# A change to a kernel

A Trainium2 kernel in Tile. Each change is traced through the code before it is run; then its result is given, and at the end why.

## The inputs

From the reference program:

~~~python
kernel_name = 'mk_seq_preln_d1_jaxref_r8_09df77'
_drawn_inputs = setup_inputs
def setup_inputs(seed: int=0):
    np.random.seed(seed)
    _w = jnp.asarray
    def _L0_attn_setup():
        import jax, jax.numpy as jnp
        import numpy as np
        HIDDEN = 512
        HEADS = 32
        D_K = HIDDEN // HEADS
        key = jax.random.key(seed)
        ks = jax.random.split(key, 5)
        scale = 1.0 / np.sqrt(HIDDEN)
        x = jax.random.normal(ks[0], (2, 256, HIDDEN), dtype=jnp.float32)
        w_q = jax.random.uniform(ks[1], (HIDDEN, HIDDEN), jnp.float32, -scale, scale)
        w_k = jax.random.uniform(ks[2], (HIDDEN, HIDDEN), jnp.float32, -scale, scale)
        w_v = jax.random.uniform(ks[3], (HIDDEN, HIDDEN), jnp.float32, -scale, scale)
        w_o = jax.random.uniform(ks[4], (HIDDEN, HIDDEN), jnp.float32, -scale, scale)
        return {'x': x, 'w_q': w_q, 'w_k': w_k, 'w_v': w_v, 'w_o': w_o}
    _L0_attn_in = _L0_attn_setup()
    def _L0_ffn_setup():
        import jax, jax.numpy as jnp
        import numpy as np
        import math
        SQRT7 = math.sqrt(7.0)
        EPS = 1e-05
        def int4_quant(x):
            beta = jnp.mean(jnp.abs(x), axis=-1, keepdims=True)
            x_q = jnp.clip(jnp.round(x * SQRT7 / (beta + EPS)), -8, 7)
            return x_q * (beta * SQRT7) / SQRT7
        def int8_quant(x):
            gamma = jnp.max(jnp.abs(x), axis=-1, keepdims=True)
            x_q = jnp.clip(jnp.round(x * 127.0 / (gamma + EPS)), -128, 127)
            return x_q * gamma / 127.0
        def bitlinear(x, w, scale):
            w_mean = jnp.mean(jnp.abs(w))
            w_q = jnp.clip(jnp.round(w / (w_mean + EPS)), -1.0, 1.0)
            w_eff = w_q * w_mean * scale
            return jnp.einsum('...i,oi->...o', x, w_eff)
        key = jax.random.key(seed)
        ks = jax.random.split(key, 4)
        H, I = (512, 1376)
        B, S = (2, 256)
        x = jax.random.normal(ks[0], (B, S, H), dtype=jnp.float32)
        w_gate = jax.random.uniform(ks[1], (I, H), jnp.float32, -1.0, 1.0) / np.sqrt(H)
        w_up = jax.random.uniform(ks[2], (I, H), jnp.float32, -1.0, 1.0) / np.sqrt(H)
        w_down = jax.random.uniform(ks[3], (H, I), jnp.float32, -1.0, 1.0) / np.sqrt(I)
        ones = jnp.ones((1,), jnp.float32)
        return {'x': x, 'w_gate': w_gate, 'w_up': w_up, 'w_down': w_down, 's_gate': ones, 's_up': ones, 's_down': ones}
    _L0_ffn_in = _L0_ffn_setup()
    _d = {'L0_attn_x': _L0_attn_in['x'], 'L0_attn_w_q': _L0_attn_in['w_q'], 'L0_attn_w_k': _L0_attn_in['w_k'], 'L0_attn_w_v': _L0_attn_in['w_v'], 'L0_attn_w_o': _L0_attn_in['w_o'], 'L0_ffn_w_gate': _L0_ffn_in['w_gate'], 'L0_ffn_w_up': _L0_ffn_in['w_up'], 'L0_ffn_w_down': _L0_ffn_in['w_down'], 'L0_ffn_s_gate': _L0_ffn_in['s_gate'], 'L0_ffn_s_up': _L0_ffn_in['s_up'], 'L0_ffn_s_down': _L0_ffn_in['s_down']}
    _x0 = _d['L0_attn_x']
    _d['L0_attn_x'] = jax.random.normal(jax.random.fold_in(jax.random.key(seed), 1), (2, 1024, 512), dtype=_x0.dtype)
    del _x0
    return _d
def setup_inputs(seed=0):
    import zlib
    import numpy as np
    out = dict(_drawn_inputs(seed))
    spreads = {}
    factors = {}
    for name, (base, spread) in spreads.items():
        noise = np.random.default_rng([zlib.crc32(name.encode()), seed]).standard_normal(out[name].shape)
        drawn = base * np.exp(spread * noise) if base else spread * noise
        out[name] = jnp.asarray(drawn.astype(out[name].dtype))
    for name, factor in factors.items():
        out[name] = (out[name] * factor).astype(out[name].dtype)
    return out
~~~

## The kernel

This version passes the check below. Parts that the changes do not touch are left out, as marked.

~~~python
import math
from collections import deque
from contextlib import ExitStack
import concourse.bass as bass
import concourse.tile as tile
from concourse import mybir
from concourse._compat import with_exitstack
from concourse.masks import make_identity
F32 = mybir.dt.float32
F32R = mybir.dt.float32r
BF16 = mybir.dt.bfloat16
FP8 = mybir.dt.float8e4
I32 = mybir.dt.int32
AF = mybir.ActivationFunctionType
ALU = mybir.AluOpType
AX = mybir.AxisListType
PSUM = bass.MemoryType.PSUM
DRAM = bass.MemoryType.DRAM
P = 128
SQRT7 = math.sqrt(7.0)
EPS = 1e-5
MAGIC = 1.5 * 2.0**23
RSQRT_SEED = 0x5F3759DF
SWAP16 = list(range(16, 32)) + list(range(16))
class Fillers:
    URGENT = 16
    WIDTH = {"proj": 4, "norm": 2, "ffn": 10, "back": 99}
    def __init__(self):
        self.now = self.slot = 0
        self.tasks = {kind: [] for kind in self.WIDTH}
        self.done = set()
        self.scores = 0
        self.held = []
        self.kind = "o"
    def add(self, name, gen, after=(), kind="proj", due=1e9):
        self.tasks[kind].append(
            {
                "name": name, "gen": gen, "after": set(after), "wake": 0, "take": False, "kind": "",
                "short": False, "due": due, "list": kind, "begun": False,
            }
        )
        self.tasks[kind].sort(key=lambda t: t["due"])
    def _bank(self):
        self.held = [x for x in self.held if x[1] is None or x[1] > self.now]
        kinds = [k for k, _ in self.held]
        if "o" not in kinds:
            return "o"
        return "s" if kinds.count("s") < self.scores else ""
    def _ready(self, task):
        if task["wake"] > self.now or not task["after"] <= self.done:
            return False
        return not task["take"] or self._bank()
    def _step(self, task):
        task["begun"] = True
        if task["take"]:
            task["take"] = False
            task["kind"] = self.kind = self._bank()
            self.held.append((task["kind"], None))
        try:
            what = next(task["gen"])
        except StopIteration:
            self.tasks[task["list"]].remove(task)
            self.done.add(task["name"])
            return 0.0
        if what[0] == "pe":
            return what[1]
        if what[0] == "gap":
            task["wake"] = self.now + what[1]
        elif what[0] == "take":
            task["take"] = True
            task["short"] = len(what) > 1
        else:
            task["short"] = False
            self.held.remove((task["kind"], None))
            self.held.append((task["kind"], self.now + 1))
        return 0.0
    def _candidates(self):
        proj, norm, ffn = (self.tasks[k][: self.WIDTH[k]] for k in ("proj", "norm", "ffn"))
        urgent = [t for t in proj if t["due"] - self.slot < self.URGENT]
        return urgent + norm + ffn + proj[len(urgent) :]
    def urgent(self):
        return any(t["due"] - self.slot < self.URGENT for t in self.tasks["proj"])
    def left(self):
        return any(self.tasks.values())
    def _back(self):
        for task in list(self.tasks["back"]):
            if self._ready(task):
                self._step(task)
        for kind in ("proj", "norm"):
            for task in self.tasks[kind][: self.WIDTH[kind]]:
                if not task["begun"] and self._ready(task):
                    self._step(task)
    def run(self, budget, short=False):
        self._back()
        while budget > 0:
            task = next((t for t in self._candidates() if self._ready(t) and t["short"] >= short), None)
            if task is None:
                break
            budget -= self._step(task)
        self.now += 1
        return budget
    def turn(self):
        self._back()
        for task in self._candidates():
            while task in self.tasks[task["list"]] and self._ready(task):
                if self._step(task):
                    break
        self.now += 1
    def ensure(self, *names):
        start = self.now
        while not set(names) <= self.done:
            self.run(1e9)
            assert self.now - start < 400, names
@with_exitstack
def kernel_body(
    ctx: ExitStack,
    tc: tile.TileContext,
    x: bass.AP,
    wqT: bass.AP,
    wkT: bass.AP,
    wvT: bass.AP,
    woT: bass.AP,
    wgT: bass.AP,
# ... lines 124 to 129 left out
):
    nc = tc.nc
    ctx.enter_context(tc.manual_schedule())
    B, S, H = x.shape
    I = wgT.shape[1]
    NT = S // P
    KC = H // P
    NG = H // P
    QB = 512
    NQ = S // QB
    TQ = QB // P
    FC = (I + P - 1) // P
    SCALE = 0.25
    LEAD = 2
    const = ctx.enter_context(tc.tile_pool(name="const", bufs=1))
    sb = ctx.enter_context(tc.tile_pool(name="sb", bufs=1))
    sp = ctx.enter_context(tc.tile_pool(name="sp", bufs=3))
    dram = ctx.enter_context(tc.tile_pool(name="dram", bufs=1, space=DRAM))
    ps_s = ctx.enter_context(tc.tile_pool(name="ps_s", bufs=3, space=PSUM))
    ps_a = ctx.enter_context(tc.tile_pool(name="ps_a", bufs=1, space=PSUM))
    ps_o = ctx.enter_context(tc.tile_pool(name="ps_o", bufs=1, space=PSUM))
    fill = Fillers()
    eye = sb.tile([P, 512], F32, tag="tmp", name="eye", bufs=3)[:, :P]
    make_identity(nc, eye)
    identb = const.tile([P, P], BF16, name="identb")
    nc.vector.tensor_copy(identb, eye)
    identr = const.tile([P, P], F32R, name="identr")
    nc.vector.tensor_copy(identr, eye)
    ident = identr.bitcast(F32)
    onesr = const.tile([P, P], F32R, name="onesr")
# ... lines 160 to 162 left out
    lowrow = const.tile([P, 1], F32, name="lowrow")
# ... lines 164 to 166 left out
    second = const.tile([P, 1], I32, name="second")
# ... lines 168 to 170 left out
    negmagic = const.tile([P, 1], F32, name="negmagic")
    nc.vector.memset(negmagic, -MAGIC)
    mcols = [const.tile([P, TQ, P], F32R, name=f"mcols{k}") for k in range(2)]
    vst = [const.tile([P, 2, 4, 4, 32], F32, name=f"vst{k}") for k in range(1)]
# ... lines 175 to 180 left out
    wscale = [const.tile([P, 1], F32, name=f"wscale{m}") for m in range(3)]
    wg = const.tile([P, KC, I], FP8, name="wg")
    wu = const.tile([P, KC, I], FP8, name="wu")
    wd = const.tile([P, FC, H], FP8, name="wd")
    def wide(name):
        return sb.tile([P, 512], F32, tag="wide", name=name, bufs=2)
    def scores_psum(name):
        return ps_s.tile([P, 2, QB], F32, tag="s", name=name)
    def spare(name, dtype=F32, cols=512):
        if fill.kind == "s":
            return ps_s.tile([P, 2 * cols], dtype, tag="s", name=name)[:, :cols]
        return ps_o.tile([P, cols], dtype, tag="o", name=name)
    def inverse_root(dst, var, k, name):
        a = sp.tile([P, k], F32, tag="ra", name=f"ra_{name}")
        t = sp.tile([P, k], F32, tag="rt", name=f"rt_{name}")
        y = sp.tile([P, k], F32, tag="ry", name=f"ry_{name}")
        nc.vector.tensor_scalar(a, var, EPS, None, ALU.add)
        nc.vector.tensor_scalar(
            t.bitcast(I32), a.bitcast(I32), 1, None, ALU.logical_shift_right
        )
        nc.vector.tensor_scalar(
            y.bitcast(I32), t.bitcast(I32), -1, RSQRT_SEED, ALU.mult, ALU.add
        )
        for i in range(3):
            nc.vector.tensor_tensor(t, y, y, ALU.mult)
            nc.vector.scalar_tensor_tensor(t, t, -0.5, a, ALU.mult, ALU.mult)
            nc.vector.scalar_tensor_tensor(dst if i == 2 else y, t, 1.5, y, ALU.add, ALU.mult)
    xnT = {}
    def norm_inputs(b, half, fast, need=()):
        tiles = range(4 * half, 4 * half + 4)
        xs = {}
        for t in tiles:
            xs[t] = sb.tile([P, H], F32, tag="x", name=f"x_{b}_{t}", bufs=4)
            nc.sync.dma_start(xs[t], x[b, t * P : (t + 1) * P, :])
        yield ("gap", 4)
        mv = sp.tile([P, 4, 2], F32, tag="mv1", name=f"mv1_{b}_{half}")
        for i, t in enumerate(tiles):
            st = sp.tile([P, 6], F32, tag="bn", name=f"bn1_{b}_{t}")
            nc.vector.bn_stats(st, xs[t])
            nc.vector.bn_aggr(mv[:, i, :], st)
            yield ("gap", 1)
        r = sp.tile([P, 4], F32, tag="rstd1", name=f"rstd1_{b}_{half}")
        inverse_root(r, mv[:, :, 1], 4, f"1_{b}_{half}")
        yield ("gap", 0)
        yield from done(need)
        xnT[b, half] = sb.tile([P, KC, QB], F32, tag=f"xnT{half}", name=f"xnT{b}_{half}")
        for i, t in enumerate(tiles):
            nc.vector.tensor_scalar(
                xs[t], xs[t], mv[:, i, 0:1], r[:, i : i + 1], ALU.subtract, ALU.mult
            )
            if not fast:
                yield ("gap", 1)
            yield ("take",)
            ps = spare(f"psx_{b}_{t}")
            for c in range(KC):
                nc.tensor.transpose(ps[:, c * P : (c + 1) * P], xs[t][:, c * P : (c + 1) * P], ident)
            nc.scalar.copy(
                xnT[b, half][:, :, i * P : (i + 1) * P], ps.rearrange("p (c t) -> p c t", c=KC)
            )
            yield ("give",)
            yield ("pe", 700.0)
    qD = {
        (b, g, h): dram.tile([2, 8 * 32, QB], F32, name=f"qD_{b}_{g}_{h}")
        for b in range(B)
        for g in range(NG)
        for h in range(NQ)
    }
    kD = {(b, g): dram.tile([8 * 32, S], F32, name=f"kD_{b}_{g}") for b in range(B) for g in range(NG)}
    vD = {
        (b, g, s): dram.tile([P, NT, P], F32, name=f"vD_{b}_{g}_{s}")
        for b in range(B)
        for g in range(NG)
        for s in range(2)
    }
    wt = {}
    def done(names):
        while not set(names) <= fill.done:
            yield ("gap", 1)
    def proj_weights(ap, g, name):
        w = sb.tile([P, KC, P], F32, tag="w", name=name, bufs=4)
        nc.sync.dma_start(
            w, ap.rearrange("(c p) e -> p c e", p=P)[:, :, g * P : (g + 1) * P]
        )
        return w
    def project_qk(b, g, which, h, have):
        if which == 1 and h == 1:
            w = wt.pop((b, g))
        else:
            w = proj_weights((wqT, wkT)[which], g, f"w{'qk'[which]}_{b}_{g}_{h}")
            if which == 1:
                wt[b, g] = w
            yield ("gap", 4)
        yield from done(have)
        yield ("take",)
        name = f"{'qk'[which]}_{b}_{g}_{h}"
        ps = spare(f"ps{name}")
        for c in range(KC):
            nc.tensor.matmul(
                ps, w[:, c, :], xnT[b, h][:, c, :], start=(c == 0), stop=(c == KC - 1)
            )
            if c < KC - 1:
                yield ("pe", 860.0)
        hi = sb.tile([P, QB], F32R, tag="hi", name=f"hi_{name}", bufs=2)
        lo = sb.tile([P, QB], F32R, tag="lo", name=f"lo_{name}", bufs=2)
        full = sb.tile([P, QB], F32, tag="full", name=f"full_{name}", bufs=1)
        nc.scalar.copy(full, ps)
        nc.gpsimd.tensor_copy(hi, full)
        nc.gpsimd.tensor_tensor(lo, full, hi.bitcast(F32), ALU.subtract)
        yield ("give",)
        yield ("pe", 860.0)
        yield ("gap", 3)
        for l, part in enumerate((hi, lo)):
            if which == 0:
                dst = qD[b, g, h][l].rearrange("(e a d) q -> a e d q", a=2, d=16)
                for a in range(2):
                    nc.sync.dma_start(dst[a], part.bitcast(F32))
            else:
                dst = kD[b, g].rearrange("(e l d) q -> l e d q", l=2, d=16)[l]
                nc.sync.dma_start(dst[:, :, h * QB : (h + 1) * QB], part.bitcast(F32))
            yield ("gap", 1)
    def doubled(w, s, name):
        d = sb.tile([P, 2, QB], F32, tag="e", name=name, bufs=4)[:, 0, :]
        d = d.rearrange("p (c r a d) -> p c r a d", c=KC, r=4, a=2)
        src = w.rearrange("p c (r s d) -> p c r s d", s=2, d=16)[:, :, :, s, :]
        for a in range(2):
            nc.gpsimd.tensor_copy(d[:, :, :, a, :], src)
        return d.rearrange("p c r a d -> p c (r a d)")
    def first_qk(n, which, h, w):
        b, hq, g, s = steps[n]
        name = f"{'qk'[which]}1_{n}_{h}"
        ps = spare(f"ps{name}")
        for c in range(KC):
            nc.tensor.matmul(
                ps, w[:, c, :], xnT[b, h][:, c, :], start=(c == 0), stop=(c == KC - 1)
            )
        if which == 0:
            qst[n] = [sb.tile([P, QB], F32R, tag="qst", name=f"qst_{n}_{l}", bufs=6) for l in range(2)]
            nc.scalar.copy(qst[n][0], ps)
            nc.vector.tensor_tensor(qst[n][1], ps, qst[n][0].bitcast(F32), ALU.subtract)
            return
        if h == 0:
            kst[n] = sb.tile([P, S], F32R, tag="kst", name=f"kst_{n}", bufs=3)
        hi = sb.tile([P, QB], F32R, tag="hi", name=f"hi_{name}", bufs=2)
        nc.scalar.copy(hi, ps)
        nc.vector.scalar_tensor_tensor(
            kst[n][:, h * QB : (h + 1) * QB], hi.bitcast(F32), lowrow, ps, ALU.mult, ALU.add
        )
    def step_k(n):
        b, _, g, s = steps[n]
        return kD[b, g].rearrange("(r s e) q -> s r e q", r=4, s=2)[s]
    def project_v(b, g, half, have):
        w = proj_weights(wvT, g, f"wv_{b}_{g}_{half}")
        yield ("gap", 4)
        yield from done(have)
        yield ("take",)
        ps = spare(f"psv_{b}_{g}_{half}")
        for i in range(4):
            for c in range(KC):
                nc.tensor.matmul(
                    ps[:, i * P : (i + 1) * P],
                    xnT[b, half][:, c, i * P : (i + 1) * P],
                    w[:, c, :],
                    start=(c == 0),
                    stop=(c == KC - 1),
                )
            if i < 3:
                yield ("pe", 940.0)
        v = vst[0]
        src = ps.rearrange("p (t r s d) -> p t r s d", t=4, r=4, s=2)
        for s in range(2):
            nc.scalar.copy(v[:, s, :, :, 16 * s : 16 * s + 16], src[:, :, :, s, :])
        for s in range(2):
            nc.gpsimd.dma_start(
                vD[b, g, s][:, 4 * half : 4 * half + 4, :],
                v[:, s].rearrange("p t r e -> p t (r e)"),
            )
        yield ("give",)
        yield ("pe", 940.0)
# ... lines 359 to 363 left out
    def load_k(n):
        kst[n] = sb.tile([P, S], F32R, tag="kst", name=f"kst_{n}", bufs=3)
        nc.sync.dma_start(kst[n].bitcast(F32), step_k(n))
    def load_q(n):
        b, h, g, s = steps[n]
        qst[n] = []
        for l in range(2):
            q = sb.tile([P, QB], F32R, tag="qst", name=f"qst_{n}_{l}", bufs=6)
            rows = qD[b, g, h][l].rearrange("(r s e) q -> s r e q", r=4, s=2)[s]
            nc.sync.dma_start(q.bitcast(F32), rows)
            qst[n].append(q)
    def load_v(n):
        b, h, g, s = steps[n]
        vt[n] = sb.tile([P, NT, 4, 32], F32, tag="v", name=f"v_{n}", bufs=2)
        nc.sync.dma_start(vt[n].rearrange("p t r e -> p (t r e)"), vD[b, g, s].rearrange("p t e -> p (t e)"))
    def max_tile(n, i, j):
        if i == 0 and n not in pm:
            pm[n] = sp.tile([P, TQ, 2, 4], F32, tag="pm", name=f"pm_{n}")
        return scores_psum(f"psm_{n}_{i}_{j}")
    def max_mm(n, i, j, ps, l):
        kh, t = divmod(i, TQ)
        for r in (2 * j, 2 * j + 1):
            rows = slice(32 * r, 32 * r + 32)
            nc.tensor.matmul(
                ps[:, r % 2, :],
                qst[n][l][rows, t * P : (t + 1) * P],
                kst[n][rows, kh * QB : (kh + 1) * QB],
                start=(l == 0),
                stop=(l == 1),
            )
    def max_reduce(n, i, j, ps):
        kh, t = divmod(i, TQ)
        nc.vector.tensor_reduce(pm[n][:, t, kh, 2 * j : 2 * j + 2], ps, AX.X, ALU.max, negate=True)
    def max_parts(n):
        m = sp.tile([P, TQ, 4], F32, tag="m", name=f"m_{n}")
        p = pm.pop(n)
        nc.vector.tensor_tensor(m, p[:, :, 0, :], p[:, :, 1, :], ALU.min)
        cols = mcols[n % 2].rearrange("p t (r c) -> p t r c", r=4)
        nc.vector.tensor_copy(cols[:, :, :, 0], m)
        nc.vector.tensor_tensor(cols[:, :, :, 1], m, cols[:, :, :, 0].bitcast(F32), ALU.subtract)
    def max_rows(n):
        ps = scores_psum(f"psn_{n}")[:, 0, :]
        for t in range(TQ):
            nc.tensor.matmul(
                ps[:, t * P : (t + 1) * P], mcols[n % 2][:, t, :], identr, start=True, stop=True
            )
        mrow[n] = sb.tile([P, QB], F32R, tag="mrow", name=f"mrow_{n}", bufs=2)
        nc.scalar.copy(mrow[n], ps)
    probs = {}
    def exp_mm(n, i, j, ps, l):
        for r in (2 * j, 2 * j + 1):
            rows = slice(32 * r, 32 * r + 32)
            if l < 2:
                left, right = kst[n][rows, i * P : (i + 1) * P], qst[n][l][rows, :]
            else:
                rows = slice(32 * r, 32 * r + 2)
                left, right = onesr[rows, :], mrow[n][rows, :]
            nc.tensor.matmul(ps[:, r % 2, :], left, right, start=(l == 0), stop=(l == 2))
    def exponentials(n, i, j, ps):
        e = sb.tile([P, 2, QB], F32, tag="e", name=f"e_{n}_{i}_{j}", bufs=4)
        nc.scalar.activation(e, ps, AF.Exp, scale=SCALE)
        probs.setdefault((n, i), {})[j] = e
# ... lines 426 to 438 left out
    acc, po, OT = {}, {}, {}
    def weigh_values(n, i):
        if i == 0:
            acc[n] = ps_a.tile([P, QB], F32, tag="a", name=f"pso_{n}")
# ... lines 443 to 451 left out
        if i == NT - 1:
            po[n] = sb.tile([P, QB], F32, tag="po", name=f"po_{n}", bufs=3)
            nc.scalar.copy(po[n], acc[n])
    def normalise(n):
        b, h, g, _ = steps[n]
        p0, p1 = po.pop(n - 1), po.pop(n)
        dD = dram.tile([4, 2, QB], F32, name=f"dD_{n}")
        rD = dram.tile([4, 2, QB], F32, name=f"rD_{n}")
# ... lines 460 to 464 left out
        den = sp.tile([P, k], F32, tag="den", name=f"den_{n}", bufs=2)
# ... lines 466 to 469 left out
        yield ("gap", 2)
        nc.sync.dma_start(bass.AP(rD.tensor, rD.offset, [[k, P], [1, k]]), den)
        yield ("gap", 3)
        rden = sb.tile([P, QB], F32, tag="rden", name=f"rden_{n}", bufs=1)
        nc.sync.dma_start(
            rden, bass.AP(rD.tensor, rD.offset, [[QB, 8], [0, 16], [1, QB]])
        )
        yield ("gap", 4)
        OT[b, h, g] = sb.tile([P, QB], F32, tag="OT", name=f"OT_{b}_{h}_{g}", bufs=5)
        nc.gpsimd.tensor_tensor(OT[b, h, g], p0, rden, ALU.mult)
    def normalise_last(n):
        b, h, g, _ = steps[n]
        p0, p1 = po.pop(n - 1), po.pop(n)
        den = sb.tile([P, QB], F32, tag="rden", name=f"den_{n}", bufs=1)
        nc.scalar.copy(den, acc.pop(n))
        ot = sb.tile([P, QB], F32, tag="OT", name=f"OT_{b}_{h}_{g}", bufs=5)
        for i in range(TQ):
            cols = slice(i * P, (i + 1) * P)
            nc.vector.copy_predicated(den[:, cols], second.to_broadcast([P, P]), p0[:, cols])
            nc.vector.copy_predicated(p0[:, cols], second.to_broadcast([P, P]), p1[:, cols])
            nc.vector.stream_shuffle(den[:, cols], den[:, cols], SWAP16)
            nc.vector.reciprocal(den[:, cols], den[:, cols])
            nc.vector.tensor_tensor(ot[:, cols], p0[:, cols], den[:, cols], ALU.mult)
        OT[b, h, g] = ot
    wo = []
    def load_wo():
        for g in range(NG):
            t = const.tile([P, H], F32, name=f"wo{g}")
            nc.sync.dma_start(t, woT[g * P : (g + 1) * P, :])
            wo.append(t)
        yield ("gap", 1)
    mats = (
        [
            (ap, [(c, n, P, min(512, I - n)) for c in range(KC) for n in range(0, I, 512)])
            for ap in (wgT, wuT)
        ]
        + [(wdT, [(c, 0, min(P, I - c * P), H) for c in range(FC)])]
    )
    wsum, whalf = {}, {}
    def load_raw(m, i, name):
        ap, parts = mats[m]
        c, n, rows, cols = parts[i]
        t = sb.tile([P, 512], F32, tag="raw", name=f"{name}{m}_{c}_{n}", bufs=4)
        nc.gpsimd.dma_start(t[:rows, :cols], ap[c * P : c * P + rows, n : n + cols])
        return t
    def weight_sums():
        for m in range(3):
            wsum[m] = const.tile([P, 12], F32, name=f"wsum{m}")
# ... lines 518 to 520 left out
        for k in range(len(todo) + 3):
            if k < len(todo):
                raw.append(load_raw(*todo[k], "raw"))
            if k >= 3:
                m, i = todo[k - 3]
                c, n, rows, cols = mats[m][1][i]
                junk = sb.tile([P, 512], BF16, tag="junk", name=f"junk{m}_{i}", bufs=1)
# ... lines 528 to 534 left out
    def weight_means():
        tot = sp.tile([P, 3], F32, tag="wtot", name="wtot")
# ... lines 537 to 539 left out
        ps = spare("pswm")
        nc.tensor.matmul(ps[:, 0:3], ones, tot, start=True, stop=True)
        mean = sp.tile([P, 3], F32, tag="wmean", name="wmean")
# ... lines 543 to 547 left out
        h = const.tile([P, 3, 2], F32, name="whalf")
# ... lines 549 to 551 left out
    def weight_quant(m):
# ... lines 553 to 556 left out
        for i, (c, n, rows, cols) in enumerate(parts):
            if i + 2 < len(parts):
                raw.append(load_raw(m, i + 2, "raws"))
            w = raw.popleft()[:rows, :cols]
            low = sb.tile([P, 512], BF16, tag="low", name=f"low{m}_{i}", bufs=2)[:rows, :cols]
            nc.gpsimd.tensor_scalar(low, w, h[:rows, m, 1:2], None, ALU.is_lt)
            yield ("gap", 1)
            nc.vector.scalar_tensor_tensor(
                (wg, wu, wd)[m][:rows, c, n : n + cols], w, h[:rows, m, 0:1], low, ALU.is_gt, ALU.subtract,
                saturate=False,
            )
            yield ("gap", 1)
    x2, stat = {}, {}
    def until(*what):
        while any(order >= 0 and f"{stage}_{order}" not in fill.done for stage, order in what):
            yield ("gap", 1)
    def output_proj(b, h, tiles):
        k = f"{b}_{h}_{tiles[0]}"
        w = len(tiles)
        xr = {}
        def residual(i):
            t = h * TQ + i
            xr[i] = wide(f"xr_{b}_{t}")
            nc.sync.dma_start(xr[i], x[b, t * P : (t + 1) * P, :])
        residual(tiles[0])
        mv = sp.tile([P, TQ, 2], F32, tag="mv2", name=f"mv2_{k}", bufs=3)[:, :w, :]
        for j, i in enumerate(tiles):
            if j + 1 < w:
                residual(tiles[j + 1])
            yield ("take",)
            ps = spare(f"psy_{b}_{h}_{i}")
            for g in range(NG):
                while (b, h, g) not in OT:
                    yield ("gap", 1)
                nc.tensor.matmul(
                    ps,
                    OT[b, h, g][:, i * P : (i + 1) * P],
                    wo[g],
                    start=(g == 0),
                    stop=(g == NG - 1),
                )
                if g < NG - 1:
                    yield ("pe", 860.0)
            yield from until(("ffn", (b * NQ + h) * TQ + i - 6))
            x2[b, h, i] = sb.tile([P, H], F32, tag="x2", name=f"x2_{b}_{h}_{i}", bufs=6)
            nc.vector.tensor_tensor(x2[b, h, i], ps, xr.pop(i), ALU.add)
            yield ("give",)
            yield ("pe", 860.0)
            st = sp.tile([P, 6], F32, tag="bn", name=f"bn2_{b}_{h}_{i}")
            nc.vector.bn_stats(st, x2[b, h, i])
            nc.vector.bn_aggr(mv[:, j, :], st)
        r, neg, dev, beta, a, c3, cg = (
            sp.tile([P, TQ], F32, tag=tag, name=f"{tag}_{k}", bufs=3)[:, :w]
            for tag in ("rstd2", "neg", "dev", "beta", "a4", "c3", "cg")
        )
        inverse_root(r, mv[:, :, 1], w, f"2_{k}")
        nc.vector.tensor_scalar(neg, mv[:, :, 0], -1.0, None, ALU.mult)
        yield ("gap", 1)
        for j, i in enumerate(tiles):
            junk = sb.tile([P, 512], BF16, tag="junk", name=f"junkx_{b}_{h}_{i}", bufs=1)
            nc.scalar.activation(
                junk, x2[b, h, i], AF.Abs, bias=neg[:, j : j + 1], accum_out=dev[:, j : j + 1]
            )
        yield ("gap", 1)
        nc.vector.scalar_tensor_tensor(beta, dev, 1.0 / H, r, ALU.mult, ALU.mult)
        nc.vector.tensor_scalar(a, beta, EPS, None, ALU.add)
        nc.vector.reciprocal(a, a)
        nc.vector.scalar_tensor_tensor(a, a, SQRT7, r, ALU.mult, ALU.mult)
        nc.vector.tensor_scalar(cg, beta, wscale[0], None, ALU.mult)
        nc.vector.tensor_tensor(cg, cg, cg, ALU.mult)
        nc.vector.scalar_tensor_tensor(c3, beta, wscale[1], cg, ALU.mult, ALU.mult)
        for j, i in enumerate(tiles):
            stat[b, h, i] = (mv[:, j, 0:1], a[:, j : j + 1], c3[:, j : j + 1])
    chunks = [(n, min(512, I - n)) for n in range(0, I, 512)]
    xqT, inter, iq = {}, {}, {}
    def ffn_input(b, h, i, last):
        k = f"{b}_{h}_{i}"
        order = (b * NQ + h) * TQ + i
        yield from until(("input", order - 1), ("product", order - 2))
        mean, a, _ = stat[b, h, i]
        xt = x2[b, h, i]
        xn = sb.tile([P, H], F32, tag="tmp", name=f"xn2_{k}", bufs=3)
        if last:
            nc.vector.tensor_scalar(xn, xt, mean, a, ALU.subtract, ALU.mult)
        else:
            nc.gpsimd.tensor_scalar(xn, xt, mean, a, ALU.subtract, ALU.mult)
            yield ("gap", 2)
        nc.vector.tensor_scalar(xn, xn, -8.0, 7.0, ALU.max, ALU.min)
        xq = sb.tile([P, H], BF16, tag="xq", name=f"xq_{k}", bufs=1)
        nc.vector.tensor_scalar(xq, xn, MAGIC, -MAGIC, ALU.add, ALU.add)
        if not last:
            yield ("gap", 1)
        yield ("take", "short")
        ps = spare(f"psxq_{k}", BF16, 1024)
        for c in range(KC):
            nc.tensor.transpose(ps[:, c * P : (c + 1) * P], xq[:, c * P : (c + 1) * P], identb)
        xqT[order] = sb.tile([P, KC, P], BF16, tag="xqT", name=f"xqT_{k}", bufs=2)
        nc.scalar.copy(xqT[order].rearrange("p c t -> p (c t)"), ps[:, : KC * P])
        yield ("give",)
        yield ("pe", 300.0)
        yield ("gap", 1)
    chunks = [(n, min(512, I - n)) for n in range(0, I, 512)]
    def ffn_product(b, h, i, last):
        k = f"{b}_{h}_{i}"
# ... lines 661 to 663 left out
        inter[order] = sb.tile([P, I], F32, tag="inter", name=f"inter_{k}", bufs=2)
        g2 = {}
        def product(name, w, n, size):
            ps = spare(name)[:, :size]
            for c in range(KC):
                nc.tensor.matmul(
                    ps, xT[:, c, :], w[:, c, n : n + size], start=(c == 0), stop=(c == KC - 1)
                )
            return ps
        def gate(j):
            n, size = chunks[j]
            yield ("take",)
            ps = product(f"pg_{k}_{n}", wg, n, size)
            g2[j] = sb.tile([P, 512], F32, tag="g2", name=f"g2_{k}_{n}", bufs=2)[:, :size]
            nc.scalar.activation(g2[j], ps, AF.Relu)
            if last:
                nc.scalar.activation(g2[j], g2[j], AF.Square)
            else:
                nc.gpsimd.tensor_tensor(g2[j], g2[j], g2[j], ALU.mult)
            yield ("give",)
            yield ("pe", 900.0)
        def up(j):
            n, size = chunks[j]
            yield ("take",)
            ps = product(f"pu_{k}_{n}", wu, n, size)
            nc.vector.tensor_tensor(inter[order][:, n : n + size], ps, g2.pop(j), ALU.mult)
            yield ("give",)
            yield ("pe", 900.0)
        for f, j in ((gate, 0), (gate, 1), (up, 0), (gate, 2), (up, 1), (up, 2)):
            yield from f(j)
    def ffn_output(b, h, i, last):
        k = f"{b}_{h}_{i}"
        t = h * TQ + i
        order = (b * NQ + h) * TQ + i
        yield from until(("product", order))
        c3 = stat[b, h, i][2]
        v = inter.pop(order)
        gm, d, f, cd = (
            sp.tile([P, 1], F32, tag=s, name=f"{s}_{k}", bufs=4) for s in ("gm", "d8", "f8", "cd")
        )
        nc.vector.tensor_reduce(gm, v, AX.X, ALU.max, apply_absolute_value=True)
        yield ("gap", 1)
        nc.vector.tensor_scalar(gm, gm, c3, None, ALU.mult)
        nc.vector.tensor_scalar(d, gm, EPS, None, ALU.add)
        nc.vector.reciprocal(d, d)
        nc.vector.tensor_scalar(f, d, 127.0, c3, ALU.mult, ALU.mult)
        nc.vector.tensor_scalar(cd, gm, 1.0 / 127.0, wscale[2], ALU.mult, ALU.mult)
        yield ("gap", 1)
        nc.vector.tensor_scalar(v, v, f, MAGIC, ALU.mult, ALU.add)
        yield ("gap", 1)
        iq = sb.tile([P, I], BF16, tag="iq", name=f"iq_{k}", bufs=2)
        nc.scalar.activation(iq, v, AF.Identity, bias=negmagic)
        fill.done.add(f"quant_{order}")
        yield ("gap", 1)
        yield from until(("down", order - 1))
        iqT = sb.tile([P, FC, P], BF16, tag="iqT", name=f"iqT_{k}", bufs=1)
        for first, end in ((0, 8), (8, FC)):
            yield ("take", "short")
            ps = spare(f"psiq_{k}_{first}", BF16, 1024)
            for c in range(first, end):
                rows = min(P, I - c * P)
                nc.tensor.transpose(
                    ps[:rows, (c - first) * P : (c - first + 1) * P], iq[:, c * P : c * P + rows], identb
                )
            full = min(end, I // P)
            nc.scalar.copy(
                iqT[:, first:full, :].rearrange("p c t -> p (c t)"), ps[:, : (full - first) * P]
            )
            if full < end:
# ... lines 733 to 738 left out
        py = spare(f"py_{k}")
# ... lines 740 to 747 left out
        y = sb.tile([P, H], F32, tag="tmp", name=f"y_{k}", bufs=3)
        nc.vector.scalar_tensor_tensor(y, py, cd, x2.pop((b, h, i)), ALU.mult, ALU.add)
        yield ("give",)
        yield ("pe", 700.0)
        yield ("gap", 2)
        nc.sync.dma_start(out[b, t * P : (t + 1) * P, :], y)
    def now(gen):
        for _ in gen:
            pass
    firsts = [norm_inputs(0, half, True) for half in range(2)]
    next(firsts[0])
    wk1 = proj_weights(wkT, 0, "wk1")
    wq1 = proj_weights(wqT, 0, "wq1")
    for k, ap in enumerate((s_gate, s_up, s_down)):
        t = const.tile([P, 1], F32, name=f"scale{k}")
        nc.sync.dma_start(t, ap.partition_broadcast(P))
        s_sb.append(t)
    early = [project_v(0, 0, half, ["ln_0_1"]) for half in range(2)]
    for gen in early:
        next(gen)
    next(firsts[1])
    w2 = {(s, k): doubled(w, s, f"w{'qk'[k]}2_{s}") for s in range(2) for k, w in ((1, wk1), (0, wq1))}
    for _ in range(5):
        next(firsts[0])
    fill.kind = "s"
    now(firsts[0])
    for _ in range(5):
        next(firsts[1])
    first_qk(0, 1, 0, w2[0, 1])
    first_qk(0, 0, 0, w2[0, 0])
    fill.kind = "o"
    def first(n, *which):
        for k, h in which:
            yield ("take",)
            first_qk(n, k, h, w2[n, k])
            yield ("give",)
            yield ("pe", 3440.0)
    def keep_keys():
        yield ("gap", 2)
        for n in range(2):
            nc.sync.dma_start(step_k(n), kst[n].bitcast(F32))
    def due_k(n):
        return NT * n - 5
    def due_v(n):
        return NT * n + 8
    first_step = {}
    for n, (b, h, g, s) in enumerate(steps):
        if s == 0:
            first_step[b, h, g] = n
    fill.add("ln_0_1", firsts[1], due=0)
    fill.add("first_0", first(0, (1, 1)), ["ln_0_1"], due=1)
    fill.add("first_1", first(1, (1, 0), (0, 0), (1, 1)), ["first_0"], due=2)
    for half in range(2):
        fill.add(f"v_0_0_{half}", early[half], due=3)
    fill.add("k_0_0_1", keep_keys(), ["first_1"], due=4)
    fill.done |= {"ln_0_0", "k_0_0_0", "q_0_0_0"}
    for b in range(B):
        if b:
            for half in range(2):
                need = [f"{k}_{b - 1}_{g}_{half}" for g in range(NG) for k in "kqv"]
                fill.add(
                    f"ln_{b}_{half}",
                    norm_inputs(b, half, False, need),
                    [f"ln_{b}_0"] if half else [f"k_{b - 1}_{NG - 2}_1"],
                    "norm",
                )
        have = [f"ln_{b}_{half}" for half in range(2)]
        for g in range(NG):
            n = first_step[b, 0, g]
            if b or g:
                fill.add(f"k_{b}_{g}_0", project_qk(b, g, 1, 0, have[:1]), due=due_k(n))
                fill.add(f"k_{b}_{g}_1", project_qk(b, g, 1, 1, have), [f"k_{b}_{g}_0"], due=due_k(n))
                fill.add(f"q_{b}_{g}_0", project_qk(b, g, 0, 0, have[:1]), due=due_k(n))
                for half in range(2):
                    fill.add(f"v_{b}_{g}_{half}", project_v(b, g, half, [have[half]]), due=due_v(n))
            fill.add(f"q_{b}_{g}_1", project_qk(b, g, 0, 1, have), due=due_k(first_step[b, 1, g]))
    LE = NT + LEAD
    NSTEP = len(steps)
    fill.add("sums", weight_sums(), ["first_1"], "back")
    fill.add("wo", load_wo(), ["sums"], "back")
    fill.add("means", weight_means(), ["sums"], "back")
    for m in range(3):
        fill.add(f"quant{m}", weight_quant(m), [f"quant{m - 1}"] if m else ["means"], "back")
    ffns = deque()
    for b in range(B):
        for h in range(NQ):
            last = b == B - 1 and h == NQ - 1
            ready = [f"norm_{b}_{h}_{g}" for g in range(NG - last)] + ["wo"]
            for tiles in ((0, 1), (2, 3)) if b == B - 1 else (tuple(range(TQ)),):
                name = f"out_{b}_{h}_{tiles[0]}"
                ffns.append((name, output_proj(b, h, tiles), ready, 0))
                for i in tiles:
                    order = (b * NQ + h) * TQ + i
                    quants = [f"quant{m}" for m in range(3)]
                    for stage, gen in (("input", ffn_input), ("product", ffn_product), ("ffn", ffn_output)):
                        after = [name] if stage == "input" else quants
                        due = 3 * order + {"input": 5, "product": 3, "ffn": 1}[stage]
                        ffns.append((f"{stage}_{order}", gen(b, h, i, last), after, due))
    def feed():
        while ffns and set(ffns[0][2]) <= fill.done | {ffns[0][2][0]}:
            name, gen, after, due = ffns.popleft()
            fill.add(name, gen, after, "ffn", due)
    SHARE, MORE = 1300.0, 1800.0
    left = 0.0
    for T in range(LE + NT * NSTEP + 1):
        fill.slot = T
        ne, ie = divmod(T - LE, NT)
        nm, im = divmod(T, NT)
        nw, iw = divmod(T - LE - 1, NT)
        fill.scores = int(T < LE - 1 or T >= NT * NSTEP)
        if (T + 5) % NT == 0 and 1 < (T + 5) // NT < NSTEP:
            n = (T + 5) // NT
            b, h, g, s = steps[n]
            fill.ensure(f"k_{b}_{g}_0", f"k_{b}_{g}_1", f"q_{b}_{g}_{h}")
            load_k(n)
            load_q(n)
        if (T - 8) % NT == 0 and 0 <= (T - 8) // NT < NSTEP:
            n = (T - 8) // NT
            b, h, g, s = steps[n]
            fill.ensure(f"v_{b}_{g}_0", f"v_{b}_{g}_1")
            load_v(n)
        if T in (TQ, NT):
            fill.ensure(f"first_{T // NT}")
        if im == 0 and 0 < nm <= NSTEP:
            max_parts(nm - 1)
        exps = [(ne, ie, j) for j in range(2)] if 0 <= ne < NSTEP else []
# ... lines 874 to 877 left out
        elif exps:
            scores(exps, [])
        if 0 <= nw < NSTEP:
            weigh_values(nw, iw)
            if iw == NT - 1 and nw % 2 and nw < NSTEP - 1:
                b, h, g, _ = steps[nw]
                fill.add(f"norm_{b}_{h}_{g}", normalise(nw), (), "back")
        feed()
        fill.run(100.0, short=True)
        if mixed:
            scores(exps[1:], maxs[1:])
        elif maxs:
            scores([], maxs)
        if im == 1 and 0 < nm <= NSTEP:
            max_rows(nm - 1)
        share = MORE if fill.urgent() else SHARE
        left = fill.run(min(share + left, share))
    fill.scores = 3
    normalise_last(NSTEP - 1)
    while ffns or fill.left():
        feed()
        fill.turn()
def kernel(
    L0_attn_x,
    L0_attn_w_q,
# ... lines 903 to 911 left out
):
    import numpy as np
    import concourse.bacc as bacc
    from concourse.bass_utils import run_bass_kernel_spmd
# ... lines 916 to 930 left out
    for name, a in given.items():
        a = np.ascontiguousarray(a)
        arrays[f"in_{name}"] = a
        args.append(
            nc.dram_tensor(f"in_{name}", a.shape, mybir.dt.from_np(a.dtype), kind="ExternalInput").ap()
        )
    shape = arrays["in_x"].shape
    args.append(nc.dram_tensor("out", shape, F32, kind="ExternalOutput").ap())
# ... lines 939 to 943 left out
~~~

## The check

Each version is built for the chip and then run in the instruction-level simulator with its race detector on. The run must end, and the outputs must be finite and agree with the reference within bounds. A version can fail by a data race, a semaphore race, a deadlock, NaN or inf, wrong values, a read of memory that it has not written, or a refusal by the build. The simulator fills memory that was never written with NaN and refuses most reads of bytes that still belong to an earlier tile. Tile gives a tile its slot at its first write; tiles of one tag take their slots in the order in which the code first writes them, while other ready work may be reordered; a deadlock over slots is found when the kernel is built.

## Change 1, to the kernel above

~~~diff
--- before.py
+++ after.py
@@ -1,4 +1,4 @@
-import math
+import math, sys
 from collections import deque
 from contextlib import ExitStack
 import concourse.bass as bass
@@ -24,7 +24,7 @@
 SWAP16 = list(range(16, 32)) + list(range(16))
 class Fillers:
     URGENT = 16
-    WIDTH = {"proj": 4, "norm": 2, "ffn": 10, "back": 99}
+    WIDTH = {"proj": 6, "norm": 2, "ffn": 10, "back": 99}
     def __init__(self):
         self.now = self.slot = 0
         self.tasks = {kind: [] for kind in self.WIDTH}
@@ -61,6 +61,7 @@
         except StopIteration:
             self.tasks[task["list"]].remove(task)
             self.done.add(task["name"])
+            print("DONE",self.slot,task["name"],file=sys.stderr)
             return 0.0
         if what[0] == "pe":
             return what[1]
@@ -211,7 +212,7 @@
         xs = {}
         for t in tiles:
             xs[t] = sb.tile([P, H], F32, tag="x", name=f"x_{b}_{t}", bufs=4)
-            nc.sync.dma_start(xs[t], x[b, t * P : (t + 1) * P, :])
+            (nc.scalar if fast and t % 2 else nc.sync).dma_start(xs[t], x[b, t * P : (t + 1) * P, :])
         yield ("gap", 4)
         mv = sp.tile([P, 4, 2], F32, tag="mv1", name=f"mv1_{b}_{half}")
         for i, t in enumerate(tiles):
@@ -234,9 +235,11 @@
             ps = spare(f"psx_{b}_{t}")
             for c in range(KC):
                 nc.tensor.transpose(ps[:, c * P : (c + 1) * P], xs[t][:, c * P : (c + 1) * P], ident)
-            nc.scalar.copy(
-                xnT[b, half][:, :, i * P : (i + 1) * P], ps.rearrange("p (c t) -> p c t", c=KC)
-            )
+            dst = xnT[b, half][:, :, i * P : (i + 1) * P]
+            if fast and half == 0 and i % 2:
+                nc.vector.tensor_copy(dst, ps.rearrange("p (c t) -> p c t", c=KC))
+            else:
+                nc.scalar.copy(dst, ps.rearrange("p (c t) -> p c t", c=KC))
             yield ("give",)
             yield ("pe", 700.0)
     qD = {
@@ -329,8 +332,11 @@
         b, _, g, s = steps[n]
         return kD[b, g].rearrange("(r s e) q -> s r e q", r=4, s=2)[s]
     def project_v(b, g, half, have):
-        w = proj_weights(wvT, g, f"wv_{b}_{g}_{half}")
-        yield ("gap", 4)
+        if half:
+            w = wt.pop((b, g, "v"))
+        else:
+            w = wt[b, g, "v"] = proj_weights(wvT, g, f"wv_{b}_{g}")
+            yield ("gap", 4)
         yield from done(have)
         yield ("take",)
         ps = spare(f"psv_{b}_{g}_{half}")
@@ -483,14 +489,18 @@
         den = sb.tile([P, QB], F32, tag="rden", name=f"den_{n}", bufs=1)
         nc.scalar.copy(den, acc.pop(n))
         ot = sb.tile([P, QB], F32, tag="OT", name=f"OT_{b}_{h}_{g}", bufs=5)
+        OT[b, h, g] = ot
         for i in range(TQ):
+            if i == 2:
+                yield from done([f"out_{b}_{h}_0"])
             cols = slice(i * P, (i + 1) * P)
             nc.vector.copy_predicated(den[:, cols], second.to_broadcast([P, P]), p0[:, cols])
             nc.vector.copy_predicated(p0[:, cols], second.to_broadcast([P, P]), p1[:, cols])
             nc.vector.stream_shuffle(den[:, cols], den[:, cols], SWAP16)
             nc.vector.reciprocal(den[:, cols], den[:, cols])
             nc.vector.tensor_tensor(ot[:, cols], p0[:, cols], den[:, cols], ALU.mult)
-        OT[b, h, g] = ot
+            fill.done.add(f"tokens_{i}")
+            yield ("gap", 1)
     wo = []
     def load_wo():
         for g in range(NG):
@@ -570,7 +580,7 @@
     def until(*what):
         while any(order >= 0 and f"{stage}_{order}" not in fill.done for stage, order in what):
             yield ("gap", 1)
-    def output_proj(b, h, tiles):
+    def output_proj(b, h, tiles, last):
         k = f"{b}_{h}_{tiles[0]}"
         w = len(tiles)
         xr = {}
@@ -588,6 +598,8 @@
             for g in range(NG):
                 while (b, h, g) not in OT:
                     yield ("gap", 1)
+                if last and g == NG - 1:
+                    yield from done([f"tokens_{i}"])
                 nc.tensor.matmul(
                     ps,
                     OT[b, h, g][:, i * P : (i + 1) * P],
@@ -636,10 +648,9 @@
         mean, a, _ = stat[b, h, i]
         xt = x2[b, h, i]
         xn = sb.tile([P, H], F32, tag="tmp", name=f"xn2_{k}", bufs=3)
-        if last:
-            nc.vector.tensor_scalar(xn, xt, mean, a, ALU.subtract, ALU.mult)
-        else:
-            nc.gpsimd.tensor_scalar(xn, xt, mean, a, ALU.subtract, ALU.mult)
+        first = last and i == 0
+        (nc.vector if first else nc.gpsimd).tensor_scalar(xn, xt, mean, a, ALU.subtract, ALU.mult)
+        if not first:
             yield ("gap", 2)
         nc.vector.tensor_scalar(xn, xn, -8.0, 7.0, ALU.max, ALU.min)
         xq = sb.tile([P, H], BF16, tag="xq", name=f"xq_{k}", bufs=1)
@@ -702,15 +713,20 @@
             sp.tile([P, 1], F32, tag=s, name=f"{s}_{k}", bufs=4) for s in ("gm", "d8", "f8", "cd")
         )
         nc.vector.tensor_reduce(gm, v, AX.X, ALU.max, apply_absolute_value=True)
-        yield ("gap", 1)
+        if not last:
+            yield ("gap", 1)
         nc.vector.tensor_scalar(gm, gm, c3, None, ALU.mult)
         nc.vector.tensor_scalar(d, gm, EPS, None, ALU.add)
         nc.vector.reciprocal(d, d)
         nc.vector.tensor_scalar(f, d, 127.0, c3, ALU.mult, ALU.mult)
-        nc.vector.tensor_scalar(cd, gm, 1.0 / 127.0, wscale[2], ALU.mult, ALU.mult)
-        yield ("gap", 1)
+        if not last:
+            nc.vector.tensor_scalar(cd, gm, 1.0 / 127.0, wscale[2], ALU.mult, ALU.mult)
+            yield ("gap", 1)
         nc.vector.tensor_scalar(v, v, f, MAGIC, ALU.mult, ALU.add)
-        yield ("gap", 1)
+        if last:
+            nc.vector.tensor_scalar(cd, gm, 1.0 / 127.0, wscale[2], ALU.mult, ALU.mult)
+        else:
+            yield ("gap", 1)
         iq = sb.tile([P, I], BF16, tag="iq", name=f"iq_{k}", bufs=2)
         nc.scalar.activation(iq, v, AF.Identity, bias=negmagic)
         fill.done.add(f"quant_{order}")
@@ -763,8 +779,7 @@
         nc.sync.dma_start(t, ap.partition_broadcast(P))
         s_sb.append(t)
     early = [project_v(0, 0, half, ["ln_0_1"]) for half in range(2)]
-    for gen in early:
-        next(gen)
+    next(early[0])
     next(firsts[1])
     w2 = {(s, k): doubled(w, s, f"w{'qk'[k]}2_{s}") for s in range(2) for k, w in ((1, wk1), (0, wq1))}
     for _ in range(5):
@@ -798,7 +813,7 @@
     fill.add("first_0", first(0, (1, 1)), ["ln_0_1"], due=1)
     fill.add("first_1", first(1, (1, 0), (0, 0), (1, 1)), ["first_0"], due=2)
     for half in range(2):
-        fill.add(f"v_0_0_{half}", early[half], due=3)
+        fill.add(f"v_0_0_{half}", early[half], ["v_0_0_0"] if half else [], due=3)
     fill.add("k_0_0_1", keep_keys(), ["first_1"], due=4)
     fill.done |= {"ln_0_0", "k_0_0_0", "q_0_0_0"}
     for b in range(B):
@@ -819,7 +834,12 @@
                 fill.add(f"k_{b}_{g}_1", project_qk(b, g, 1, 1, have), [f"k_{b}_{g}_0"], due=due_k(n))
                 fill.add(f"q_{b}_{g}_0", project_qk(b, g, 0, 0, have[:1]), due=due_k(n))
                 for half in range(2):
-                    fill.add(f"v_{b}_{g}_{half}", project_v(b, g, half, [have[half]]), due=due_v(n))
+                    fill.add(
+                        f"v_{b}_{g}_{half}",
+                        project_v(b, g, half, [have[half]]),
+                        [f"v_{b}_{g}_0"] if half else [],
+                        due=due_v(n),
+                    )
             fill.add(f"q_{b}_{g}_1", project_qk(b, g, 0, 1, have), due=due_k(first_step[b, 1, g]))
     LE = NT + LEAD
     NSTEP = len(steps)
@@ -835,7 +855,7 @@
             ready = [f"norm_{b}_{h}_{g}" for g in range(NG - last)] + ["wo"]
             for tiles in ((0, 1), (2, 3)) if b == B - 1 else (tuple(range(TQ)),):
                 name = f"out_{b}_{h}_{tiles[0]}"
-                ffns.append((name, output_proj(b, h, tiles), ready, 0))
+                ffns.append((name, output_proj(b, h, tiles, last), ready, 0))
                 for i in tiles:
                     order = (b * NQ + h) * TQ + i
                     quants = [f"quant{m}" for m in range(3)]
@@ -891,9 +911,11 @@
         if im == 1 and 0 < nm <= NSTEP:
             max_rows(nm - 1)
         share = MORE if fill.urgent() else SHARE
-        left = fill.run(min(share + left, share))
+        _b=min(share + left, share)
+        left = fill.run(_b)
+        print("SLOT",T,int(_b-left),",".join(t["name"] for t in fill._candidates()),file=sys.stderr)
     fill.scores = 3
-    normalise_last(NSTEP - 1)
+    fill.add("norm_last", normalise_last(NSTEP - 1), (), "back")
     while ffns or fill.left():
         feed()
         fill.turn()
~~~

### Trace

1. Hunks in order.
 - `import math, sys`, and prints to stderr: no buffer.
 - `WIDTH["proj"]` 4→6: how many `proj` tasks are begun ahead, so how many `w` tiles (tag `w`, `bufs=4`) are loaded ahead on `nc.sync`.
 - `norm_inputs`: odd `t` loads through `nc.scalar`; odd `i` of half 0 is evacuated by VectorE.
 - `project_v`: one `w` tile for both halves, through `wt[b, g, "v"]`; half 1 gains `after`.
 - `normalise_last`: now a generator, with `tokens_{i}`; `OT` is set early.
 - `output_proj`: new argument `last`, waits for `tokens_{i}`.
 - `ffn_input`: GpSimd writes `xn` for last tiles other than 0.
 - `ffn_output`: fewer gaps, `cd` moved. Prologue: only `early[0]` is advanced.

2. Scalar-queue loads. `(nc.scalar if fast and t % 2 else nc.sync).dma_start(...)` is a plain same-dtype copy. The Trainium skill's DMA page makes ACT an HWDGE issuer for these. `bn_stats` waits on the tile through Tile's dependency, so it is legal and ordered.

3. VectorE evacuation. `nc.vector.tensor_copy(dst, ps...)` reads one PSUM input and writes fp32 SBUF. Columns `i*P` are disjoint from the ScalarE copies. Tile orders it after the four transposes. Sound.

4. `wt` keys. Half 0 writes `wt[b, g, "v"]`, half 1 pops it. Can half 1 run first? `[f"v_{b}_{g}_0"] if half else []` prevents it, for (0,0) too. The key `(b, g)` of the keys' weights has two parts, so nothing collides. `early[1]` is a fresh generator that first runs after `v_0_0_0`.

5. The tail. `normalise_last` writes cols 0..127, adds `tokens_0`, yields, then does i=1. At i=2 it waits for `out_1_1_0`, whose tiles are (0,1) and need only `tokens_0` and `tokens_1`. No generator cycle. `OT[b, h, g] = ot` is visible before its bytes are written, but the g=3 matmul is held by `yield from done([f"tokens_{i}"])`, and `last` is true exactly for (1,1), whose g=3 tile comes from `normalise_last`. `norm_last` sits in `back`, which `turn` steps. Closed.

6. `ffn_input`: the GpSimd form is the one used before for non-last tiles, SBUF only. `ffn_output`: `cd` reads `gm` and `wscale[2]`; nothing rewrites `gm` between. `cd` is written before its reader `scalar_tensor_tensor(y, py, cd, ...)`. Closed; the omitted middle of `ffn_output` cannot be checked.

7. How many `w` tiles are live with WIDTH 6? `_back` steps every not-begun ready task in `self.tasks[kind][: self.WIDTH[kind]]`, and the first step of `project_qk` (except k half 1) and of `project_v` half 0 emits the weight DMA. Take steps as (b,h,g,s) with s innermost (the list itself is left out; `normalise` pairing n-1 and n and `OT` with 5 buffers agree with this). Then `first_step[b,h,g] = 16b+8h+2g`, `due_k = 8n-5`, `due_v = 8n+8`.
 Sorted list for b=0: k_0_1_0, k_0_1_1, q_0_1_0 (11), v_0_1_0/1 (24), group 2 (27, 40), group 3 (43, 56), then q_0_0_1 (59), q_0_1_1 (75), q_0_2_1 (91), q_0_3_1 (107), then k_1_0_0 (123).

8. First trips: wk1, wq1 and v00 take three slots. After `ln_0_1`, k_0_1_0 enters the window and takes the fourth. wk1 and wq1 are read by `doubled` in the prologue, so their slots come back. Window [v001, k001, k010, k011, q010, v010]: v00, k01, q01, v01 = 4. It fits.

9. Middle trip: [k020, k021, q020, v020, v021, k030] gives k02, q02, v02, k03 = 4. Sharing keeps a regular k,k,q,v,v stretch at four. The suspicion might close here, but the single-task q half-1 stretch has no sharing.

10. That stretch, b=0: [v030, v031, q001, q011, q021, q031] holds v03 plus four q tiles = 5 against `bufs=4`. With v030 done, k_1_0_0 enters as well: 6. At width 4 the same stretch had at most four tasks and four tiles. So a load is emitted on `nc.sync` while no slot is free, and the releasing matmul stands later in the code.

11. Does that only delay? The blocked DMA stops everything behind it on the sync queue: `load_k`, `load_q`, `load_v`, the stores of `hi`/`lo`. PE is in order. `load_v(n)` is issued at T=8n+8, and `weigh_values(n, 0)` needs it at T=8n+LE+1=8n+11. If the release of a `w` slot is emitted more than three slots after a `load_v` that stands behind the blocked DMA, then: w DMA waits for a later PE matmul; that matmul stands behind weigh matmuls; those wait for `load_v`; `load_v` stands behind the w DMA. A cycle.

12. Numbers for b=0. v031 costs 4·940=3760, with 1300 to 1800 per slot, so two to three slots plus the `o` bank's extra one; q001 another three. `ln_1_0`, ahead of non-urgent proj in `_candidates`, takes the same bank four times. A lag of three to nine slots against a margin of three: close.

13. Numbers for b=1. List end: v_1_3_0/1 (184), q_1_0_1 (187), q_1_1_1 (203), q_1_2_1 (219), q_1_3_1 (235). k13 is due 171, urgent from T=156, so k_1_3_1 can be done near T=165. Window [v130, v131, q101, q111, q121, q131] then demands 5 tiles. v130 is urgent only when `184 - slot < 16`, from T=169. Before that `_candidates` puts norm and ffn ahead, and the FFN tiles of b=0, h=1 (available from about T=138) can use the budget. Then v131's last matmul comes near T=174. `load_v(20)` is issued at T=168 behind the blocked q131 load and needed on PE at T=171. The cycle of step 11 closes. Exact slots depend on omitted FFN budgets.

14. Weighing. The new reads, engines and token waits hold. The look-ahead of six tasks overcommits four `w` slots at each run of q half-1 tasks, and the in-order sync queue turns the lack into a cycle over slots, which the build finds. The margin depends on filler timing, so a pass remains possible. Forecast: deadlock while building.

Verdict before the run: it deadlocks (chance of passing: 36 in 100).

### Result

The version deadlocked.

~~~text
DeadlockException: Deadlock detected!
Tile wk_1_0_0_1711 (needed by I-1712, InstDMACopy from kernel.py::264) is waiting for a slot of tag 'w' of pool 'sb' (bufs=4); all of that tag's slots are held by wq_0_0_1_992, wq_0_1_1_1326, wq_0_2_1_1571, wq_0_3_1_1626.
Tile psm_4_0_0_1936 (needed by I-1941, InstMatmult from kernel.py::393) is waiting for a slot of tag 's' of pool 'ps_s' (bufs=3); all of that tag's slots are held by pse_2_6_1_1935, psm_3_7_0_1886, psm_4_0_1_1912.
If the tiles on a line above must be live at the same time, raise bufs= for their tag or give some of them another tag.
  line 961, in kernel: with tile.TileContext(nc) as tc:
~~~

## Trying a fix

Step 10 found this stretch: `wk_1_0_0` is the fifth tile, behind `wq_0_0_1`, `wq_0_1_1`, `wq_0_2_1` and `wq_0_3_1` in four `w` slots. The `psm_4_0_0` line is likely its consequence. Look-ahead must not exceed `bufs=4`; more buffers would spend tight SBUF.

~~~diff
--- before.py
+++ after.py
@@ -25,5 +25,5 @@
 class Fillers:
     URGENT = 16
-    WIDTH = {"proj": 6, "norm": 2, "ffn": 10, "back": 99}
+    WIDTH = {"proj": 4, "norm": 2, "ffn": 10, "back": 99}
     def __init__(self):
         self.now = self.slot = 0
~~~

With `WIDTH["proj"]` at 4, each unfinished task in the window accounts for at most one `w` tile, and the shared key and value tiles stay paired with the adjacent half-1 task. The demand is thus at most four, and no SBUF is added. Weight sharing, the scalar-queue loads and the token tail remain. The risk is a fault in that new tail, or in the changed filler timing, that the deadlock hid; both looked closed on reading. Chance of passing: 85 in 100.

The patched version passed the check.

The run confirms that a look-ahead of four builds and passes; the patched version was not run on a chip. The patch cures the fault for the check and gives up the six-task look-ahead, while the rest of the change stays. "Look-ahead must not exceed `bufs=4`" is stricter than needed: what counts is the number of distinct `w` tiles, and tasks that share one count once. "Tight SBUF" was not tested. The weight sharing, scalar-queue loads and token tail passed together; no run tested them alone.

## Why change 1 failed

`_back` and the first step of `project_qk` emit a weight load before the matmuls that free the slot it needs. A load beyond the four slots only waits, as long as those matmuls need nothing that stands behind it on the sync queue. It deadlocks when they do, directly or through earlier work on the in-order TensorE queue. A count of at most four live `w` tiles, those kept for a half-1 task included, rules this out. Before the change, width 4 bounded this, even though `ensure` calls `run(1e9)` and steps any ready candidate.

On a chip. The build stops while the instructions are being ordered, so no program exists and nothing reaches a chip.

On a chip. The build stops while the instructions are being ordered, so no program exists and nothing reaches a chip.

The trace in hindsight. The forecast was right, and steps 10 and 11 decided it. Step 12 went astray on timing: "v031 costs 4·940=3760, with 1300 to 1800 per slot" leaves out `ensure`, which calls `run(1e9)`. Step 13 put the failure at a "blocked q131 load" with `load_v(20)`, from T=168 on; the max tile in the message belongs to T=32, while b=0 is still being processed. Its slot times were estimates resting on FFN timing. Step 11 made `load_v` the link; the message does not show it. Step 14's doubt, "a pass remains possible", is settled by the deadlock. The patched version passed with the width alone restored, which bears out the count in step 10.

To carry over. When a look-ahead width over tasks that load at their first step is raised, count the distinct tiles in every run of the sorted task list against `bufs`, above all where no two tasks share one. Also check for catch-up loops with unlimited budget, here `run(1e9)`, before relying on per-slot timing.
